# A change to a kernel

A Trainium2 kernel in raw Bass. Each change is traced through the code before it is run; then its result is given, and at the end why.

## The inputs

From the reference program:

~~~python
kernel_name = 'mk_xattn_ffn_d2_seqx_r4_2a03cb'
~~~

The reference program's inputs, by name, type and shape:

~~~text
x: float32 [4, 512, 512]
ctx_2048: float32 [4, 1024, 512]
mask_BxS2_bk0: bool [4, 1024]
L0_xattn_decay: float32 []
L0_xattn_W_in: float32 [512, 512]
L0_xattn_b_in: float32 [512]
L0_xattn_W_out: float32 [512, 512]
L0_xattn_b_out: float32 [512]
L0_xattn_gamma: float32 [512]
L0_xattn_beta: float32 [512]
L0_ffn_SU_ug: float32 [512]
L0_ffn_SU_dp: float32 [2048]
L0_ffn_Wscale_ug: float32 [4096]
L0_ffn_Wscale_dp: float32 [512]
L0_ffn_W_up: float32 [2048, 512]
L0_ffn_W_gate: float32 [2048, 512]
L0_ffn_W_down: float32 [512, 2048]
L1_ffn_gate_kernel: float32 [512, 32]
L1_ffn_gate_proj: float32 [32, 512, 192]
L1_ffn_up_proj: float32 [32, 512, 192]
L1_ffn_down_proj: float32 [32, 192, 512]
~~~

## The kernel

This version passes the check below. Parts that the changes do not touch are left out, as marked.

~~~python
from contextlib import ExitStack
import numpy as np
import concourse.bass as bass
from concourse import mybir
F32 = mybir.dt.float32
F16 = mybir.dt.float16
U8 = mybir.dt.uint8
I32 = mybir.dt.int32
ALU = mybir.AluOpType
ACT = mybir.ActivationFunctionType
AXX = mybir.AxisListType.X
P = 128
B, S, D, T2 = 4, 512, 512, 1024
KC = D // P
TT = S // P
NT = B * TT
INTER = 2048
FC = INTER // P
NE, M, TOPK = 32, 192, 8
# ... lines 20 to 25 left out
NTOK = B * S
NTILE = NTOK * TOPK // P + NE
TABLE = NTILE + 8
LIST = NTOK // P
TW = D + NE
U = 8
# ... lines 32 to 37 left out
W_S = 256.0
U_S = 32.0
# ... lines 40 to 44 left out
NCOL = C_DEC + 1
def wait(eng, sem, value):
    if isinstance(value, int) and value <= 0:
        return
    eng.wait_ge(sem, value)
# ... lines 50 to 56 stand in the diff
        def sb(name, shape, dt):
            return ctx.enter_context(nc.sbuf_tensor(name, shape, dt))
        def sem(name):
            return ctx.enter_context(nc.semaphore(name))
        X = sb("X", [P, NT * D], F32)
        HT = sb("HT", [P, 8192], F32)
        Z = sb("Z", [P, TT, D], F32)
        SUMM = sb("SUMM", [P, B, D], F32)
        ROWS = sb("ROWS", [P, 4, D], F32)
        COLS = sb("COLS", [P, NCOL], F32)
        BIG = sb("BIG", [P, 24576], F32)
        EX = sb("EX", [P, 3072], F32)
        ident = sb("ident", [P, P], F32)
        had = sb("had", [P, 2, P], F16)
        st = sb("st", [P, TT, 6], F32)
        mv = sb("mv", [P, TT, 2], F32)
        sm = sb("sm", [P, 16], F32)
# ... lines 74 to 76 left out
        sT = sb("sT", [P, KC, B], F32)
# ... lines 78 to 83 left out
        tri = sb("tri", [P, 4, P], F16)
# ... lines 85 to 95 left out
        IDC = sb("IDC", [P, 2, TT], I32)
        PS = ctx.enter_context(nc.psum_tensor("PS", [P, 8, 512], F32))
        def f16(t, start, shape):
            n = int(np.prod(shape)) // 2
            v = t[:, start:start + n].bitcast(F16)
            if len(shape) == 2:
                return v.rearrange("p (a b) -> p a b", a=shape[0])
            return v
        def f32(t, start, shape):
            v = t[:, start:start + int(np.prod(shape))]
# ... lines 106 to 125 stand in the diff
        def had_hi(b, k):
            return hid[:, bass.ds((b % 2) * (2 * KC * S) + k * S, S)]
        def had_lo(b, k):
            return hid[:, bass.ds((b % 2) * (2 * KC * S) + (KC + k) * S, S)]
        Z16 = Z[:, :, :].bitcast(F16)
# ... lines 131 to 134 left out
        ah = [f16(EX, 2048 + i * 256, (512,)) for i in range(2)]
        al = [f16(EX, 2560 + i * 256, (512,)) for i in range(2)]
        qh = f16(HT, 0, (KC, 2 * S))
        ql = f16(HT, 2048, (KC, 2 * S))
        cTst = f32(HT, 4096, (KC, T2))
        cTh = [f16(BIG, i * 8192, (KC, T2)) for i in range(2)]
        cTl = [f16(BIG, i * 8192 + 2048, (KC, T2)) for i in range(2)]
        cNh = [f16(BIG, i * 8192 + 4096, (KEYC, D)) for i in range(2)]
        cNl = [f16(BIG, i * 8192 + 6144, (KEYC, D)) for i in range(2)]
        cNst = f32(BIG, 16384, (KEYC, D))
        bias = BIG[:, 20480:24576]
        mask = EX[:, 0:1024].bitcast(U8)
        sc = EX[:, 0:1024]
# ... lines 148 to 154 stand in the diff
        rh = f16(SUMM[:, :, :].rearrange("p b d -> p (b d)"), 0, (KC, S))
        rl = f16(SUMM[:, :, :].rearrange("p b d -> p (b d)"), KC * S // 2, (KC, S))
        we = f16(BIG, 0, (2 * E16,))
        o = E16
        xg = [BIG[:, o + i * TW:o + (i + 1) * TW] for i in range(U)]
        o += U * TW
        yt = [BIG[:, o + i * D:o + (i + 1) * D] for i in range(V)]
        o += V * D
        xh = [f16(BIG, o + i * D // 2, (KC, P)) for i in range(2)]
# ... lines 164 to 181 left out
        CI = ex(2, I32)
        CH = ex(1, F16)
        TWK = ex(4 * TABLE, p=1).rearrange("p (a t) -> p a t", a=4)
        TAB = ex(5 * TABLE, I32, p=1).rearrange("p (a t) -> p a t", a=5)
        TCUM = ex(NE, I32, p=1)
        GIX = ex(U, I32)
        def xt(tile):
# ... lines 189 to 196 stand in the diff
        s_eh, s_el, s_el2, s_eo = sem("expert_half_hi"), sem("expert_half_lo"), sem("expert_rows_lo"), sem("expert_half_stored")
# ... lines 198 to 205 stand in the diff
        s_tr, s_thi, s_tlo, s_hd = (sem(n) for n in (
            "transposed", "transposed_hi", "transposed_lo", "hadamard_done"))
# ... lines 208 to 213 stand in the diff
        s_sc, s_s, s_mx, s_nm, s_p, s_pt, s_pth, s_ptl, s_rc, s_rv, s_rd, s_xr = (sem(n) for n in (
            "scores_product", "scores_ready", "max_ready", "negmax_ready", "probs_ready", "probs_transposed",
            "probs_hi", "probs_lo", "sum_inverted", "sum_scaled", "readout_product", "readout_added"))
        s_nw = sem("inverse_root_step")
        s_gkh, s_gkl, s_rc0 = sem("router_hi"), sem("router_lo"), sem("router_consts")
        s_lg, s_L, s_m8, s_mr, s_sel, s_dif, s_rex, s_gx, s_gs, s_grc, s_G = (sem(n) for n in (
            "logits_product", "logits_ready", "top8_ready", "top8_replaced", "selection_ready", "logits_minus_max",
            "router_exp", "selected_exp", "selected_sum", "selected_inverse", "routing_weights_ready"))
        s_rkp, s_rk, s_ro, s_pos, s_idc, s_ss = (sem(n) for n in (
            "rank_product", "rank_copied", "place_step", "places_ready", "batch_ids_ready", "selected_so_far"))
        s_ids = [sem(f"ids_listed{i}") for i in range(2)]
        s_idu = sem("places_used")
        s_lst, s_zst, s_gst, s_res, s_zr, s_spare, s_idx = (sem(n) for n in (
            "lists_cleared", "tokens_stored", "routing_weights_stored", "residual_stored", "zero_row_ready",
            "spare_rows_cleared", "lists_landed"))
        s_tp, s_tq, s_tab = sem("table_product"), sem("table_step"), sem("tables_ready")
        s_wl = sem("expert_landed")
        s_gi = sem("tile_rows_ready")
        s_xg = [sem(f"tile_gathered{i}") for i in range(U)]
        s_add = [sem(f"tile_added{i}") for i in range(V)]
        s_xt, s_xh, s_xl, s_ug, s_es, s_ea, s_at, s_ah2, s_al2, s_ed, s_y = (sem(n) for n in (
            "tile_transposed", "tile_hi", "tile_lo", "tile_gate_up", "tile_silu", "tile_hidden", "hidden_transposed",
            "hidden_t_hi", "hidden_t_lo", "tile_down", "tile_weighted"))
        block = ctx.enter_context(nc.Block())
        @block.sync
# ... lines 239 to 268 stand in the diff
            def store_half(e, h):
                dst = d_exp[bass.ds(e, 1), :, :].rearrange("a p w -> p (a w)")
                nl = (EH, EL - EH)[h]
                sp.dma_start(dst[:, h * EH:(h + 1) * EH], eoh).then_inc(s_eo, 16)
                sp.dma_start(dst[:, EW + h * EH:EW + h * EH + nl], eol[:, 0:nl]).then_inc(s_eo, 16)
            sp.wait_ge(s_w2l, 4 * FC)
            load_x(TT, NT)
            sp.wait_ge(s_wul, 8)
# ... lines 277 to 286 left out
            def load_keys(b):
                if b:
                    sp.wait_ge(s_ctl, b)
                sp.dma_start(cTst, a_ctxT[b].rearrange("(k p) t -> p k t", p=P)).then_inc(s_cT, 16)
            def load_values(b):
                if b:
                    sp.wait_ge(s_cnl, b)
                sp.dma_start(cNst, a_ctx[b].rearrange("(c p) d -> p c d", p=P)).then_inc(s_cN, 16)
            def store_routed(b):
                rows = d_tok[b * S:(b + 1) * S, :].rearrange("(t p) w -> p t w", p=P)
                sp.wait_ge(s_h, TT * (B + 4 * (b // 2) + 3 + b % 2))
                sp.dma_start(rows[:, :, 0:D], Z[:, :, :]).then_inc(s_zst, 16)
                sp.wait_ge(s_G, b + 1)
                sp.dma_start(rows[:, :, D:TW], G[:, b % 2, :, :]).then_inc(s_gst, 16)
            sp.wait_ge(s_eo, 1 + 64 * NE)
            load_keys(0)
            sp.wait_ge(s_x2, NT)
            sp.dma_start(mask, a_mask).then_inc(s_mask, 16)
# ... lines 305 to 314 left out
            for b in range(B):
                sp.wait_ge(s_xr, TT * (b + 1))
                sp.dma_start(a_out[b * S:(b + 1) * S, :].rearrange("(t p) d -> p t d", p=P),
                             X[:, b * TT * D:(b + 1) * TT * D].rearrange("p (t d) -> p t d", d=D)).then_inc(s_res, 16)
            store_routed(3)
            def load_expert(e, h):
                src = d_exp[bass.ds(e, 1), :, :].rearrange("a p w -> p (a w)")
                sp.dma_start(we[:, h * E16:(h + 1) * E16], src).then_inc(s_wl, 16)
# ... lines 323 to 327 left out
            sp.dma_start(a_out[NTOK:NTOK + P, :], zrow[:, 0:D]).then_inc(s_spare, 16)
            for i in range(2):
                sp.wait_ge(s_ids[i], B // 2 * 16 * TT * TOPK)
            sp.dma_start(IDX[:, 0:NE * LIST], d_list.rearrange("(p c) a -> p (c a)", p=P)).then_inc(s_idx, 16)
# ... lines 332 to 341 left out
        def _(pool):
            pool.iota(spare_rows, pattern=[[0, NE * LIST]], base=NTOK, channel_multiplier=1).then_inc(s_rc0, 1)
            pool.iota(IDS[:, :], pattern=[[P, NT]], base=0, channel_multiplier=1).then_inc(s_rc0, 1)
            pool.iota(EOFF[:, :, :], pattern=[[0, TT], [LIST, NE]], base=1, channel_multiplier=0,
                      allow_small_or_imprecise_dtypes=True).then_inc(s_rc0, 1)
            pool.memset(SELS[:, :], 0.0).then_inc(s_ss, 1)
            pool.sem_inc(s_idu, 1)
            pool.sem_inc(s_eo, 1)
            pool.sem_inc(s_ed, 1)
# ... lines 351 to 356 stand in the diff
                pool.wait_ge(s_wd[s % 3], 16 * (s // 3 + 1))
                src, dst = WA[s % 3], WB
                for n, h in enumerate((1, 2)):
                    i = src.rearrange("p (g t h) d -> p g t (h d)", t=2, h=h)
                    q = dst.rearrange("p (g t h) d -> p g t (h d)", t=2, h=h)
                    if s or n:
                        pool.wait_ge(s_fly, 4 * s + 2 * n)
# ... lines 364 to 370 stand in the diff
            with pool.Fori(0, B // 2) as it:
                for j in range(2):
                    wait_apart(pool, s_pos, it * 2 + (j + 1), s_ppassed)
                    for t in range(TT):
                        for c in range(TOPK):
                            pool.indirect_dma_start(d_list, bass.IndirectOffsetOnAxis(ap=POS[:, j, t, c:c + 1], axis=0),
# ... lines 377 to 382 left out
            pool.iota(IDX[:, NE * LIST:NE * LIST + 1], pattern=[[0, 1]], base=NTOK, channel_multiplier=1).then_inc(s_zr, 1)
# ... lines 384 to 391 left out
            for w in range(V):
                pool.dma_start(yt[w][0:1, :], d_tok[NTOK:NTOK + 1, 0:D]).then_inc(s_add[w], 16)
            def gather(t, u, n):
# ... lines 395 to 397 left out
                pool.tensor_copy(GIX[:, u:u + 1], IDX[:, bass.ds(col, 1)]).then_inc(s_gi, 1)
# ... lines 399 to 401 left out
            def add(t, u):
                first = pool.value_load(TAB[0:1, 4, bass.ds(t, 1)], min_val=0, max_val=NTILE - 1)
                for w in range(V):
                    pool.wait_ge(s_add[w], ((first + (V - 1 - w)) // V) * 16 + 16)
                wait_apart(pool, s_y, t + 1, s_ppassed)
                pool.indirect_dma_start(a_out, bass.IndirectOffsetOnAxis(ap=GIX[:, u:u + 1], axis=0), yt[u % V], None,
                                        compute_op=ALU.add).then_inc(s_add[u % V], 16)
            for t in range(AHEAD):
                gather(t, t, None)
            for u in range(U):
                gather(u + AHEAD, (u + AHEAD) % U, 1 if u + AHEAD >= U else None)
                add(u, u)
            with pool.Fori(1, NTILE // U) as it:
                for u in range(U):
                    t = it * U + u
                    gather(t + AHEAD, (u + AHEAD) % U, it * (U // V) + (u + AHEAD - U) // V + 1)
                    add(t, u)
        @block.scalar
        def _(act):
# ... lines 421 to 427 stand in the diff
                for c in range(FC):
                    act.wait_ge(s_w2p, 4 * s + c // 4 + 1)
                    act.activation(w2h[:, c, s * P:(s + 1) * P], PS[:, 4 + c // 4, (c % 4) * P:(c % 4 + 1) * P], ACT.Copy,
# ... lines 431 to 439 stand in the diff
                if len(dst.shape) == 3:
                    src = src.rearrange("p (a n) -> p a n", n=P)
                act.activation(dst, src, ACT.Copy, scale=scale).then_inc(s_thi, 1)
            def chunk_hi(b, k):
                transposed_hi(b * 4 + (k + 1), uh[k], 2 + k % 2, COLS[:, C_SUG + k:C_SUG + k + 1])
            def hadamard_hi(b, j):
                act.wait_ge(s_hd, b * 4 + (j + 1))
                act.activation(had_hi(b, j), PS[:, 2 + j % 2, :], ACT.Copy).then_inc(s_thi, 1)
            def ffn_chunk(F, f, p):
                act.wait_ge(s_g, F + 1)
                act.activation(gs[p], PS[:, 0, :], ACT.Silu, scale=SG[:, 1, f]).then_inc(s_silu, 1)
                act.wait_ge(s_a, F + 1)
                act.activation(ah[p], af[p], ACT.Copy).then_inc(s_ah, 1)
            def split_half(e, h):
                act.wait_ge(s_est[h], e * 16 + 16)
                act.wait_ge(s_eo, e * 64 + (1 + 32 * h))
                act.activation(eoh, est[h], ACT.Copy, scale=E_S).then_inc(s_eh, 1)
            def ffn_chunks(b, first, last):
                with act.Fori(first // 2, last // 2) as i:
                    for p in range(2):
# ... lines 460 to 466 stand in the diff
            for j in range(KC):
# ... lines 468 to 475 stand in the diff
            fold_hi(3)
            with act.Fori(0, B - 1) as b:
                ffn_chunks(b, 0, FC // 2)
                for f in range(FC // 2, FC):
# ... lines 480 to 487 left out
            def keys_hi(b, p):
                act.wait_ge(s_cT, b * 16 + 16)
                act.activation(cTh[p], cTst, ACT.Copy, scale=C_S).then_inc(s_cth, 1)
            def values_hi(b, p):
                act.wait_ge(s_cN, b * 16 + 16)
                act.activation(cNh[p], cNst, ACT.Copy, scale=C_S).then_inc(s_cnh, 1)
# ... lines 494 to 505 left out
            act.activation(gkh[:, :, :], gk[:, :, :], ACT.Copy, scale=E_S).then_inc(s_gkh, 1)
            act.wait_ge(s_x2, NT)
# ... lines 508 to 533 left out
            def tile_hi(t, p):
                act.wait_ge(s_xt, t + 1)
                act.activation(xh[p], PS[:, p, :].rearrange("p (k n) -> p k n", n=P), ACT.Copy, scale=H_S).then_inc(s_xh, 1)
            def tile_silu(t, p):
                act.wait_ge(s_ug, t + 1)
                act.activation(eg[p], PS[:, 2 + p, 0:M], ACT.Silu, scale=1.0 / (H_S * E_S)).then_inc(s_es, 1)
            def hidden_hi(t, p):
                act.wait_ge(s_at, t + 1)
                act.activation(eah[p], PS[:, 4, 0:2 * P], ACT.Copy).then_inc(s_ah2, 1)
# ... lines 543 to 553 left out
        def _(dve):
            v = nc.vector
            v.memset(ones, 1.0).then_inc(s_pre, 1)
            dve.wait_ge(s_const, 16)
            v.tensor_scalar(SG[:, :, :], COLS[:, C_WU:C_WU + 2 * FC].rearrange("p (a f) -> p a f", a=2),
                            1.0 / (W_S * D ** 0.5), None, ALU.mult).then_inc(s_pre, 1)
            v.tensor_scalar(SDPC[:, :], COLS[:, C_SDP:C_SDP + FC], INTER ** -0.5, None, ALU.mult).then_inc(s_pre, 1)
            dve.wait_ge(s_pre, 3)
            v.tensor_scalar(SG[:, 0, :], SG[:, 0, :], U_S, None, ALU.mult).then_inc(s_pre, 1)
            dve.wait_ge(s_dec, 1)
            v.tensor_tensor_scan(vrow, sm[:, 0:1].to_broadcast([P, T2]), ones, 0.0, ALU.mult, ALU.add)\
                .then_inc(s_pre, 1)
            dve.wait_ge(s_pre, 5)
            v.reduce_sum(sm[:, 1:2], vrow, AXX).then_inc(s_pre, 1)
            dve.wait_ge(s_pre, 6)
# ... lines 569 to 597 stand in the diff
                for c in range(FC):
                    dve.wait_ge(s_w2h, FC * s + 4 * (c // 4 + 1))
                    v.scalar_tensor_tensor(w2l[:, c, s * P:(s + 1) * P], PS[:, 4 + c // 4, (c % 4) * P:(c % 4 + 1) * P],
                                           SDPC[:, c:c + 1], w2h[:, c, s * P:(s + 1) * P], ALU.mult, ALU.subtract)\
                        .then_inc(s_w2l, 1)
# ... lines 603 to 611 stand in the diff
                for t in range(TT):
                    wait_apart(dve, s_bn, n * TT + (t + 1), s_passed)
                    v.bn_aggr(mv[:, t, :], st[:, t, :]).then_inc(s_mv, 1)
                dve.wait_ge(s_mv, n * TT + TT)
            def inverse_root(m):
                steps = m * NEWTON
                var, half, y, work = (nw[:, i, :] for i in range(4))
                v.tensor_scalar(var, mv[:, :, 1], EPS, None, ALU.add).then_inc(s_nw, 1)
                dve.wait_ge(s_nw, steps + 1)
                v.tensor_scalar(work.bitcast(I32), var.bitcast(I32), 1, None, ALU.logical_shift_right).then_inc(s_nw, 1)
                dve.wait_ge(s_nw, steps + 2)
                v.tensor_scalar(y.bitcast(I32), work.bitcast(I32), -1, MAGIC, ALU.mult, ALU.add).then_inc(s_nw, 1)
                v.tensor_scalar(half, var, -0.5, None, ALU.mult).then_inc(s_nw, 1)
                for i in range((NEWTON - 4) // 3):
                    dve.wait_ge(s_nw, steps + (4 + 3 * i))
                    v.tensor_tensor(work, y, half, ALU.mult).then_inc(s_nw, 1)
# ... lines 628 to 630 left out
                    v.scalar_tensor_tensor(y, work, 1.5, y, ALU.add, ALU.mult).then_inc(s_nw, 1)
                dve.wait_ge(s_nw, steps + NEWTON)
            def normalise(q, tile, rstd):
                wait(dve, s_tr, q * 4)
                for t in range(TT):
                    v.tensor_scalar(Z[:, t, :], xt(tile + t), mv[:, t, 0:1], rstd[:, t:t + 1],
                                    ALU.subtract, ALU.mult).then_inc(s_h, 1)
            def mixer_ln(b, stage):
                tile = b * TT
                rstd = nw[:, 2, :]
                if stage == 0:
                    moments(b * 3, lambda t: xt(tile + t))
                elif stage == 1:
                    inverse_root(b * 3)
                    for t in range(TT):
                        v.scalar_tensor_tensor(Z[:, t, :], xt(tile + t), rstd[:, t:t + 1], summ(b), ALU.mult, ALU.add)\
                            .then_inc(s_z, 1)
                elif stage == 2:
                    wait_apart(dve, s_z, b * 16 + 4, s_passed)
                    moments(b * 3 + 1, lambda t: Z[:, t, :])
                elif stage == 3:
                    inverse_root(b * 3 + 1)
                    for t in range(TT):
                        v.scalar_tensor_tensor(Z[:, t, :], Z[:, t, :], mv[:, t, 0:1], ROWS[:, 0, :],
                                               ALU.subtract, ALU.mult).then_inc(s_z, 1)
                    for t in range(TT):
                        v.tensor_tensor(xt(tile + t), xt(tile + t), ROWS[:, 1, :], ALU.add).then_inc(s_z, 1)
                elif stage == 4:
                    for t in range(TT):
                        dve.wait_ge(s_z, b * 16 + (9 + t))
                        v.scalar_tensor_tensor(xt(tile + t), Z[:, t, :], rstd[:, t:t + 1], xt(tile + t),
                                               ALU.mult, ALU.add).then_inc(s_z, 1)
                elif stage == 5:
                    wait_apart(dve, s_z, b * 16 + 16, s_passed)
                    moments(b * 3 + 2, lambda t: xt(tile + t))
                elif stage == 6:
                    inverse_root(b * 3 + 2)
                else:
                    normalise(b, tile, rstd)
            def summ(b):
                return SUMM[:, :, :].rearrange("p b d -> p (b d)")[:, bass.ds(b * D, D)]
            def chunk_lo(b, k):
                dve.wait_ge(s_thi, b * 8 + (k + 1))
                v.scalar_tensor_tensor(ul[k], PS[:, 2 + k % 2, :].rearrange("p (a n) -> p a n", n=P),
                                       COLS[:, C_SUG + k:C_SUG + k + 1], uh[k], ALU.mult, ALU.subtract).then_inc(s_tlo, 1)
            def hadamard_lo(b, j):
                dve.wait_ge(s_thi, b * 8 + (5 + j))
                v.tensor_tensor(had_lo(b, j), PS[:, 2 + j % 2, :], had_hi(b, j), ALU.subtract).then_inc(s_tlo, 1)
            def ffn_chunk(F, f, p):
                dve.wait_ge(s_silu, F + 1)
                dve.wait_ge(s_u, F + 1)
                v.scalar_tensor_tensor(af[p], PS[:, 1, :], SG[:, 0, f], gs[p], ALU.mult, ALU.mult).then_inc(s_a, 1)
                dve.wait_ge(s_ah, F + 1)
                v.tensor_tensor(al[p], af[p], ah[p], ALU.subtract).then_inc(s_al, 1)
            def split_half(e, h):
                dve.wait_ge(s_eh, e * 2 + (h + 1))
                if h == 0:
                    v.scalar_tensor_tensor(eol, est[0], E_S, eoh, ALU.mult, ALU.subtract).then_inc(s_el, 1)
                else:
# ... lines 690 to 693 left out
                    v.scalar_tensor_tensor(eoh[ML:P, nl:EH], est[1][ML:P, nl:EH], E_S, eoh[ML:P, nl:EH],
                                           ALU.mult, ALU.subtract).then_inc(s_el, 1)
            def ffn_chunks(b):
                with dve.Fori(0, FC // 2) as i:
                    for p in range(2):
                        ffn_chunk(b * FC + i * 2 + p, bass.ds(i * 2 + p, 1), p)
                        split_half(b * (FC // 2) + i, p)
# ... lines 701 to 713 stand in the diff
            fold_lo(0)
            for j in range(KC):
# ... lines 716 to 722 stand in the diff
            fold_lo(3)
            dve.wait_ge(s_x, 32)
            with dve.Fori(0, B - 1) as b:
                for f in range(FC):
                    ffn_chunk(b * FC + f, slice(f, f + 1), f % 2)
                    split_half(b * (FC // 2) + f // 2, f % 2)
                    if f < 8:
                        mixer_ln(b + 1, f)
# ... lines 731 to 739 left out
            v.tensor_scalar(bias, mask, 1.0, 1e30, ALU.subtract, ALU.mult).then_inc(s_bias, 1)
# ... lines 741 to 744 left out
            dve.wait_ge(s_x2, NT)
            def keys_lo(b, p):
                dve.wait_ge(s_cth, b + 1)
                v.scalar_tensor_tensor(cTl[p], cTst, C_S, cTh[p], ALU.mult, ALU.subtract).then_inc(s_ctl, 1)
            def values_lo(b, p):
                dve.wait_ge(s_cnh, b + 1)
                v.scalar_tensor_tensor(cNl[p], cNst, C_S, cNh[p], ALU.mult, ALU.subtract).then_inc(s_cnl, 1)
# ... lines 752 to 763 left out
            def readout_add(t, l, b):
# ... lines 765 to 768 left out
                v.tensor_tensor(attn[:, p, 4:5], attn[:, p, 3:4], valid[:, bass.ds(b, 1)], ALU.mult).then_inc(s_rv, 1)
                dve.wait_ge(s_rv, t + 1)
                dve.wait_ge(s_rd, t + 1)
                v.scalar_tensor_tensor(xt(t), PS[:, 6, :], attn[:, p, 4:5], xt(t), ALU.mult, ALU.add).then_inc(s_xr, 1)
            def round_lo(q, k, hi, lo, bank):
                dve.wait_ge(s_thi, q * 4 + (4 * B + k + 1))
                v.scalar_tensor_tensor(lo, PS[:, bank, :], H_S, hi, ALU.mult, ALU.subtract).then_inc(s_tlo, 1)
# ... lines 776 to 779 left out
            def choose(b, j):
# ... lines 781 to 801 left out
                v.scalar_tensor_tensor(G[:, j, :, :], RT[:, 1, :, :], 1.0 / E_S,
                                       RS[:, 1, :].unsqueeze(2).to_broadcast([P, TT, NE]), ALU.mult, ALU.mult).then_inc(s_G, 1)
            def place(b, j, it):
# ... lines 805 to 811 left out
                v.tensor_tensor(RP[:, :], RI[:, 1, :], RI[:, 2, :], ALU.add).then_inc(s_ro, 1)
                dve.wait_ge(s_ro, steps + 3)
                v.tensor_tensor(RP[:, :], RP[:, :], EOFF[:, :, :].rearrange("p t e -> p (t e)"), ALU.add).then_inc(s_ro, 1)
# ... lines 815 to 820 left out
                v.tensor_copy(IDC[:, j, :], IDS[:, bass.ds(b * TT, TT)]).then_inc(s_idc, 1)
                dve.wait_ge(s_idc, b + 1)
                dve.wait_ge(s_ro, steps + (5 + TT))
                v.tensor_scalar(POS[:, j, :, :], M8[:, :, :], -1.0, None, ALU.add).then_inc(s_pos, 1)
                v.reduce_sum(RT[:, 0, 0, :], SEL[:, :, :].rearrange("p t e -> p e t"), AXX).then_inc(s_ro, 1)
                dve.wait_ge(s_ro, steps + (6 + TT))
                v.tensor_tensor(SELS[:, :], SELS[:, :], RT[:, 0, 0, :], ALU.add).then_inc(s_ss, 1)
# ... lines 828 to 830 left out
            v.scalar_tensor_tensor(gkl[:, :, :], gk[:, :, :], E_S, gkh[:, :, :], ALU.mult, ALU.subtract).then_inc(s_gkl, 1)
            with dve.Fori(0, B // 2) as it:
# ... lines 833 to 841 left out
                for l in range(8):
# ... lines 843 to 846 left out
                    v.scalar_tensor_tensor(pTl, PS[:, 4:6, :].rearrange("p b (c n) -> p (b c) n", n=P), P_S, pTh,
                                           ALU.mult, ALU.subtract).then_inc(s_ptl, 1)
# ... lines 849 to 871 left out
            v.tensor_scalar(CI[0:NE, 0:1], PS[0:NE, 0, 0:1], P - 1.0, None, ALU.add).then_inc(s_tq, 1)
# ... lines 873 to 885 left out
            v.tensor_scalar(TAB[:, 1, :], erow, NE - 1.0, 1.0, ALU.min, ALU.add).then_inc(s_tq, 1)
            v.scalar_tensor_tensor(TWK[:, 0, :], erow, float(LIST), trow, ALU.mult, ALU.add).then_inc(s_tq, 1)
            v.tensor_tensor(TWK[:, 2, :], trow, start, ALU.subtract).then_inc(s_tq, 1)
            v.tensor_scalar(TCUM[:, :], PS[0:1, 2, 2 * TABLE:2 * TABLE + NE], 1.0, None, ALU.add).then_inc(s_tq, 1)
# ... lines 890 to 892 left out
            v.tensor_tensor(TWK[:, 1, :], TWK[:, 0, :], start, ALU.subtract).then_inc(s_tq, 1)
# ... lines 894 to 896 left out
            v.tensor_scalar(TAB[:, 3, :], TWK[:, 1, :], float(NE * LIST), None, ALU.min).then_inc(s_tq, 1)
            v.tensor_tensor(TAB[:, 4, :], TWK[:, 3, :], start, ALU.add).then_inc(s_tq, 1)
            dve.wait_ge(s_tq, 18)
            dve.sem_inc(s_tab, 1)
            def tile_lo(t, p):
                dve.wait_ge(s_xh, t + 1)
                v.scalar_tensor_tensor(xl[p], PS[:, p, :].rearrange("p (k n) -> p k n", n=P), H_S, xh[p],
                                       ALU.mult, ALU.subtract).then_inc(s_xl, 1)
            def hidden_lo(t, p):
                dve.wait_ge(s_ah2, t + 1)
                v.tensor_tensor(eal[p], PS[:, 4, 0:2 * P], eah[p], ALU.subtract).then_inc(s_al2, 1)
# ... lines 908 to 912 left out
            def weigh(t, u, n):
# ... lines 914 to 916 left out
                v.tensor_scalar(yt[u % V], PS[:, 5 + u % 2, :], xg[u][:, bass.ds(e + D, 1)], None, ALU.mult).then_inc(s_y, 1)
# ... lines 918 to 928 left out
        def _(pe):
            mm = nc.tensor.matmul
            pe.wait_ge(s_wio, 32)
            pe.wait_ge(s_ttr, B * KC)
# ... lines 933 to 936 left out
            last.then_inc(s_st, 1)
            pe.wait_ge(s_sTb, 1)
            for b in range(B):
                wait(pe, s_summ, b - 1)
                for k in range(KC):
                    last = mm(PS[:, 1 + b % 2, :], sTb[:, k * B + b, :], woutT[:, k, :], start=(k == 0), stop=(k == KC - 1))
                last.then_inc(s_smp, 1)
            def fold(s):
                pe.wait_ge(s_sl, s + 1)
                for g in range(4):
                    wait(pe, s_w2l, FC * (s - 1) + 4 * (g + 1))
# ... lines 948 to 951 left out
                    last.then_inc(s_w2p, 1)
# ... lines 953 to 961 left out
            def hadamard(b, j):
                pe.wait_ge(s_tlo, b * 8 + max(KC, KC + j - 1))
                for i in range(KC):
                    sign = bin(i & j).count("1") % 2
                    mm(PS[:, 2 + j % 2, :], had[:, sign, :], uh[i], start=(i == 0), stop=False)
                    last = mm(PS[:, 2 + j % 2, :], had[:, sign, :], ul[i], start=False, stop=(i == KC - 1))
                last.then_inc(s_hd, 1)
            def three(out, lh, ll, rh, rl, first, last_group):
# ... lines 970 to 988 stand in the diff
                    a, b_ = ah[p][:, t * P:(t + 1) * P], al[p][:, t * P:(t + 1) * P]
                    fs = slice(f, f + 1) if isinstance(f, int) else bass.ds(f, 1)
# ... lines 991 to 1005 stand in the diff
            fold(1)
            for j in range(KC):
                hadamard(0, j)
            fold(2)
# ... lines 1010 to 1016 stand in the diff
                for f in range(FC // 2, FC - 1):
                    if f == 8:
                        pe.wait_ge(s_h, b * TT + 2 * TT)
                    if f in (8, 9):
                        for k in (2 * f - 16, 2 * f - 15):
# ... lines 1022 to 1033 stand in the diff
                if l >= 2:
                    pe.wait_ge(s_s, t - 1)
                if l % 4 == 0:
                    pe.wait_ge(s_ctl, b + 1)
                par = l // 4
                for n in range(2):
                    for k in range(KC):
                        last = three(PS[:, 2 * p + n, :], qh[:, k, l * P:(l + 1) * P], ql[:, k, l * P:(l + 1) * P],
# ... lines 1042 to 1068 left out
            with pe.Fori(0, B // 2) as it:
                q = it * 4 + B
                wait(pe, s_x2, NT)
# ... lines 1072 to 1111 left out
            mm(PS[0:NE, 0, 0:1], SELS[:, :], tri[:, 2, 0:1], start=True, stop=True).then_inc(s_tp, 1)
            pe.wait_ge(s_tq, 3)
            mm(PS[0:NE, 1, 0:1], tri[0:NE, 1, 0:NE], CH[0:NE, 0:1], start=True, stop=True).then_inc(s_tp, 1)
# ... lines 1115 to 1135 left out
            def hidden_transpose(p):
                nc.tensor.transpose(PS[:, 4, 0:P], ea[p][:, 0:P], ident[:, :])
                nc.tensor.transpose(PS[:, 4, P:2 * P], ea[p][:, P:2 * P], ident[:, :]).then_inc(s_at, 1)
# ... lines 1139 to 1150 left out
            landed, at = landing(0), weights_at(0)
            pe.wait_ge(s_wl, landed)
            tile_up(0, 0, at)
            with pe.Fori(0, NTILE // U) as it:
                at = weights_at(it * U)
                for u in range(U):
# ... lines 1157 to 1164 left out
                    at = following
def kernel(x, ctx_2048, mask_BxS2_bk0, L0_xattn_decay, L0_xattn_W_in, L0_xattn_b_in, L0_xattn_W_out,
# ... lines 1167 to 1171 left out
    asc = np.ascontiguousarray
# ... lines 1173 to 1175 left out
    cols = asc(np.concatenate([column(L0_xattn_b_in), column(L0_ffn_SU_ug), column(L0_ffn_SU_dp),
                               column(ws[:INTER]), column(ws[INTER:]),
                               np.broadcast_to(np.reshape(np.asarray(L0_xattn_decay), (1, 1)), (P, 1))], axis=1))
    rows = asc(np.broadcast_to(np.stack([np.asarray(L0_xattn_gamma), np.asarray(L0_xattn_beta),
                                         np.asarray(L0_xattn_b_out), np.asarray(L0_ffn_Wscale_dp)])[None], (P, 4, D)))
    gate, up, down = (np.asarray(a) for a in (L1_ffn_gate_proj, L1_ffn_up_proj, L1_ffn_down_proj))
    gu = np.concatenate([gate, up], axis=2)
    gu = np.reshape(np.transpose(np.reshape(gu, (NE, KC, P, 2 * M)), (0, 2, 1, 3)), (NE, P, KC * 2 * M))
    experts = asc(np.concatenate([gu, down[:, :P], np.concatenate([down[:, P:], down[:, P:]], axis=1)], axis=2))
    h = np.array([[1.0]])
# ... lines 1186 to 1191 stand in the diff
        "ctxT": asc(np.transpose(np.asarray(ctx_2048), (0, 2, 1))),
        "ctx": asc(np.asarray(ctx_2048)),
        "mask": asc(np.broadcast_to(np.reshape(np.asarray(mask_BxS2_bk0), (1, B * T2)), (P, B * T2))),
        "winT": asc(np.asarray(L0_xattn_W_in).T),
# ... lines 1196 to 1203 stand in the diff
        "ident": np.eye(P, dtype=np.float32),
        "had": asc(np.stack([h, -h], axis=1).astype(np.float16)),
        "tri": asc(np.stack([before - np.eye(P), before, np.ones((P, P)), np.eye(P)], axis=1).astype(np.float16)),
    }
    nc = bacc.Bacc("TRN2", target_bir_lowering=False, num_devices=1)
    args = [nc.dram_tensor(f"in_{n}", a.shape, mybir.dt.from_np(a.dtype), kind="ExternalInput").ap() for n, a in arrays.items()]
    split = nc.dram_tensor("split_experts", (NE, P, E16), F16, kind="Internal").ap()
    lists = nc.dram_tensor("token_lists", (P * NE * LIST, 1), I32, kind="Internal").ap()
# ... lines 1212 to 1216 left out
~~~

## The check

Each version is built for the chip and then run in the instruction-level simulator with its race detector on. The run must end, and the outputs must be finite and agree with the reference within bounds. A version can fail by a data race, a semaphore race, a deadlock, NaN or inf, wrong values, a read of memory that it has not written, or a refusal by the build. The simulator fills memory that was never written with NaN and refuses most reads of bytes that still belong to an earlier tile.

## Change 1, to the kernel above

~~~diff
--- before.py
+++ after.py
@@ -50,7 +50,7 @@
 def wait_apart(eng, sem, value, passed):
     eng.wait_ge(sem, value)
     eng.sem_inc(passed, 1)
-def build(nc, a_x, a_ctxT, a_ctx, a_mask, a_winT, a_woutT, a_cols, a_rows, a_wupT, a_wgateT, a_wdT,
+def build(nc, a_x, a_ctxT, a_ctx, a_mask, a_winT, a_woutT, a_cols, a_rows, a_wug, a_wdT,
           a_gk, a_exp, a_ident, a_had, a_tri, d_exp, d_list, d_tok, a_out):
     ctx = ExitStack()
     with ctx:
@@ -106,20 +106,20 @@
             if len(shape) == 2:
                 return v.rearrange("p (a b) -> p a b", a=shape[0])
             return v
-        cxT = [f32(BIG, i * 4096, (KC, T2)) for i in range(2)]
-        winT = f32(BIG, 8192, (KC, D))
-        woutT = f32(BIG, 10240, (KC, D))
-        vrow = BIG[:, 12288:12288 + T2]
-        ones = BIG[:, 13312:13312 + T2]
-        junk = BIG[:, 14336:14336 + T2]
+        cxT = [f32(BIG, i * 4096, (KC, T2)) for i in range(B)]
+        winT = f32(BIG, 16384, (KC, D))
+        woutT = f32(BIG, 18432, (KC, D))
+        vrow = BIG[:, 20480:20480 + T2]
+        ones = BIG[:, 21504:21504 + T2]
+        junk = BIG[:, 22528:22528 + T2]
         sTb = Z[:, :, :].rearrange("p a b -> p (a b)").rearrange("p (i m) -> p i m", m=P)
         WA = [f32(X, TT * D, (FC, P)), f32(X, 2 * TT * D, (FC, P)), f32(HT, 2048, (FC, P))]
         WB = f32(X, 3 * TT * D, (FC, P))
         Sh = f16(EX, 0, (FC, P))
         Sl = f16(EX, 1024, (FC, P))
-        wst = [f32(HT, 4096 + i * 2048, (KC, 512)) for i in range(2)]
-        wh = f16(BIG, 0, (KC, 2 * INTER))
-        wl = f16(BIG, 8192, (KC, 2 * INTER))
+        wug = f16(BIG, 0, (FC // 2, 2 * KC * 512))
+        wst = [f32(HT, 4096, (KC, 512)), f32(HT, 6144, (KC, 512))]
+        wst += [f32(BIG, 8192 + i * 2048, (KC, 512)) for i in range(4)] + wst
         w2h = f16(BIG, 16384, (FC, D))
         w2l = f16(BIG, 20480, (FC, D))
         hid = f16(HT, 0, (2 * 2 * KC * S,))
@@ -148,7 +148,7 @@
         pr = EX[:, 1024:2048]
         pTh = f16(EX, 2048, (KEYC, P))
         pTl = f16(EX, 2560, (KEYC, P))
-        spare_rows = BIG[:, 15360:15360 + NE * LIST].bitcast(I32)
+        spare_rows = BIG[:, 23552:23552 + NE * LIST].bitcast(I32)
         est = [HT[:, 4096 + i * EH:4096 + (i + 1) * EH] for i in range(2)]
         eoh = f16(HT, 4096 + 2 * EH, (EH,))
         eol = f16(HT, 4096 + 2 * EH + EH // 2, (EH,))
@@ -189,8 +189,8 @@
             return X[:, bass.ds(tile * D, D)]
         s_const, s_rows, s_wio, s_x, s_gk, s_mask, s_out = (sem(n) for n in (
             "const_landed", "rows_landed", "mixer_weights_landed", "x_landed", "router_landed", "mask_landed", "out_landed"))
-        s_cx = [sem(f"mixer_context_landed{i}") for i in range(2)]
-        s_ws = [sem(f"ffn_weights_landed{i}") for i in range(2)]
+        s_cx = [sem(f"mixer_context_landed{i}") for i in range(B)]
+        s_ws = [sem(f"ffn_weights_landed{i}") for i in range(FC // 2)]
         s_wd = [sem(f"down_slice_landed{i}") for i in range(3)]
         s_cT, s_cN = sem("keys_landed"), sem("values_landed")
         s_est = [sem(f"expert_half_landed{i}") for i in range(2)]
@@ -198,8 +198,8 @@
         s_dec, s_pre = sem("decay_gate_ready"), sem("mixer_step")
         s_ttr, s_st, s_sT, s_sTb, s_smp, s_summ = (sem(n) for n in (
             "context_summed", "states_product", "states_ready", "states_spread", "summary_product", "summary_ready"))
-        s_fly, s_wsc, s_sh, s_sl, s_w2p, s_w2h, s_w2l = (sem(n) for n in (
-            "butterfly_done", "down_scaled", "down_split_hi", "down_split_lo", "down_product", "down_hi", "down_lo"))
+        s_fly, s_sh, s_sl, s_w2p, s_w2h, s_w2l = (sem(n) for n in (
+            "butterfly_done", "down_split_hi", "down_split_lo", "down_product", "down_hi", "down_lo"))
         s_wuh, s_wul = sem("ffn_weights_hi"), sem("ffn_weights_lo")
         s_bn, s_mv = sem("ln_stats"), sem("ln_moments")
         s_z, s_h = sem("mixer_ln_step"), sem("normalised")
@@ -208,6 +208,7 @@
         s_g, s_u, s_silu, s_a, s_ah, s_al, s_dn, s_x2 = (sem(n) for n in (
             "gate_product", "up_product", "silu_ready", "hidden_ready", "hidden_hi", "hidden_lo",
             "down_used_hidden", "ffn_added"))
+        s_y2 = sem("ffn_scaled")
         s_passed, s_ppassed, s_spassed = sem("wait_passed"), sem("pool_wait_passed"), sem("sync_wait_passed")
         s_bias, s_val = sem("bias_ready"), sem("valid_ready")
         s_cth, s_ctl, s_cnh, s_cnl = (sem(n) for n in ("keys_hi", "keys_lo", "values_hi", "values_lo"))
@@ -239,30 +240,26 @@
         def _(sp):
             sp.dma_start(COLS[:, :], a_cols).then_inc(s_const, 16)
             for b in range(B):
-                if b >= 2:
-                    sp.wait_ge(s_ttr, (b - 1) * KC)
-                sp.dma_start(cxT[b % 2], a_ctxT[b].rearrange("(k p) t -> p k t", p=P)).then_inc(s_cx[b % 2], 16)
-                if b == 1:
-                    sp.dma_start(winT, a_winT.rearrange("(k p) e -> p k e", p=P)).then_inc(s_wio, 16)
-                    sp.dma_start(woutT, a_woutT.rearrange("(k p) e -> p k e", p=P)).then_inc(s_wio, 16)
-                    sp.dma_start(ROWS[:, :, :], a_rows).then_inc(s_rows, 16)
-                    sp.dma_start(ident[:, :], a_ident).then_inc(s_rows, 16)
-                    sp.dma_start(had[:, :, :], a_had).then_inc(s_rows, 16)
-                    sp.dma_start(tri[:, :, :], a_tri).then_inc(s_rows, 16)
+                sp.dma_start(cxT[b], a_ctxT[b].rearrange("(k p) t -> p k t", p=P)).then_inc(s_cx[b], 16)
+            sp.dma_start(winT, a_winT.rearrange("(k p) e -> p k e", p=P)).then_inc(s_wio, 16)
+            sp.dma_start(woutT, a_woutT.rearrange("(k p) e -> p k e", p=P)).then_inc(s_wio, 16)
             def load_x(first, last):
                 sp.dma_start(X[:, first * D:last * D].rearrange("p (t d) -> p t d", d=D),
                              a_x[first * P:last * P, :].rearrange("(t p) d -> p t d", p=P)).then_inc(s_x, 16)
             load_x(0, TT)
+            sp.dma_start(ROWS[:, :, :], a_rows).then_inc(s_rows, 16)
+            sp.dma_start(ident[:, :], a_ident).then_inc(s_rows, 16)
+            sp.dma_start(had[:, :, :], a_had).then_inc(s_rows, 16)
+            sp.dma_start(tri[:, :, :], a_tri).then_inc(s_rows, 16)
             sp.wait_ge(s_rc0, 1)
             sp.dma_start(d_list.rearrange("(p c) a -> p (c a)", p=P), spare_rows).then_inc(s_lst, 16)
             sp.dma_start(gk[:, :, :], a_gk.rearrange("(k p) e -> p k e", p=P)).then_inc(s_gk, 16)
-            up = a_wupT.rearrange("(k p) f -> p k f", p=P)
-            gate = a_wgateT.rearrange("(k p) f -> p k f", p=P)
-            for c in range(8):
-                if c >= 2:
-                    sp.wait_ge(s_wul, c - 1)
-                src = (up, gate)[c % 2]
-                sp.dma_start(wst[c % 2], src[:, :, (c // 2) * 512:(c // 2 + 1) * 512]).then_inc(s_ws[c % 2], 16)
+            for c in range(FC // 2):
+                if c == 2:
+                    sp.wait_ge(s_ttr, B * KC)
+                if c >= 6:
+                    sp.wait_ge(s_wul, c - 5)
+                sp.dma_start(wst[c], a_wug[c].rearrange("p (k f) -> p k f", k=KC)).then_inc(s_ws[c], 16)
             def load_half(e, h):
                 src = a_exp[bass.ds(e, 1), :, h * EH:(h + 1) * EH].rearrange("a p w -> p (a w)")
                 sp.dma_start(est[h], src).then_inc(s_est[h], 16)
@@ -351,6 +348,7 @@
             def load_slice(s):
                 pool.dma_start(WA[s % 3], a_wdT[:, s * P:(s + 1) * P].rearrange("(c p) d -> p c d", p=P))\
                     .then_inc(s_wd[s % 3], 16)
+            pool.wait_ge(s_wio, 32)
             for s in range(3):
                 load_slice(s)
             for s in range(4):
@@ -364,7 +362,7 @@
                     pool.tensor_tensor(q[:, :, 0, :], i[:, :, 0, :], i[:, :, 1, :], ALU.add).then_inc(s_fly, 1)
                     pool.tensor_tensor(q[:, :, 1, :], i[:, :, 0, :], i[:, :, 1, :], ALU.subtract).then_inc(s_fly, 1)
                     src, dst = dst, src
-                if s == 1:
+                if s == 2:
                     pool.wait_ge(s_sl, 1)
                     load_slice(3)
             pool.wait_ge(s_lst, 16)
@@ -421,7 +419,7 @@
             act.wait_ge(s_const, 16)
             act.activation(sm[:, 0:1], COLS[:, C_DEC:C_DEC + 1], ACT.Sigmoid).then_inc(s_dec, 1)
             def fold_split_hi(s):
-                act.wait_ge(s_wsc, s + 1)
+                act.wait_ge(s_fly, 4 * (s + 1))
                 wait(act, s_w2p, 4 * s)
                 act.activation(Sh, WA[s % 3], ACT.Copy, scale=W_S).then_inc(s_sh, 1)
             def fold_hi(s):
@@ -431,9 +429,9 @@
                                    scale=SDPC[:, c:c + 1]).then_inc(s_w2h, 1)
             def ffn_weights_hi(first, last):
                 for c in range(first, last):
-                    act.wait_ge(s_ws[c % 2], 16 * (c // 2 + 1))
-                    o = (c % 2) * INTER + (c // 2) * 512
-                    act.activation(wh[:, :, o:o + 512], wst[c % 2], ACT.Copy, scale=W_S).then_inc(s_wuh, 1)
+                    act.wait_ge(s_ws[c], 16)
+                    act.activation(wug[:, c, 0:KC * 512], wst[c].rearrange("p k f -> p (k f)"), ACT.Copy, scale=W_S)\
+                        .then_inc(s_wuh, 1)
             def transposed_hi(count, dst, bank, scale):
                 act.wait_ge(s_tr, count)
                 src = PS[:, bank, :]
@@ -460,7 +458,10 @@
                         ffn_chunk(b * FC + i * 2 + p, bass.ds(i * 2 + p, 1), p)
                         split_half(b * (FC // 2) + i, p)
             fold_split_hi(0)
+            act.wait_ge(s_summ, B)
+            act.wait_ge(s_lst, 16)
             fold_hi(0)
+            ffn_weights_hi(0, 2)
             fold_split_hi(1)
             for k in range(KC):
                 chunk_hi(0, k)
@@ -468,8 +469,7 @@
                 hadamard_hi(0, j)
             fold_hi(1)
             fold_split_hi(2)
-            act.wait_ge(s_lst, 16)
-            ffn_weights_hi(0, 4)
+            ffn_weights_hi(2, 4)
             fold_split_hi(3)
             fold_hi(2)
             ffn_weights_hi(4, 8)
@@ -569,29 +569,13 @@
             v.tensor_scalar(sm[:, 2:2 + KC], COLS[:, C_BIN:C_BIN + KC], sm[:, 1:2], 1.0 / T2, ALU.mult, ALU.mult)\
                 .then_inc(s_pre, 1)
             for b in range(B):
-                dve.wait_ge(s_cx[b % 2], 16 * (b // 2 + 1))
+                dve.wait_ge(s_cx[b], 16)
                 for k in range(KC):
                     if b or k:
                         dve.wait_ge(s_ttr, b * KC + k)
-                    v.tensor_tensor_reduce(out=junk, in0=cxT[b % 2][:, k, :], in1=vrow[:, ::-1], scale=1.0, scalar=0.0,
+                    v.tensor_tensor_reduce(out=junk, in0=cxT[b][:, k, :], in1=vrow[:, ::-1], scale=1.0, scalar=0.0,
                                            op0=ALU.mult, op1=ALU.add, accum_out=cm[:, k, b:b + 1]).then_inc(s_ttr, 1)
-            dve.wait_ge(s_st, 1)
-            dve.wait_ge(s_pre, 7)
-            for k in range(KC):
-                v.tensor_scalar(sT[:, k, :], PS[:, 0, k * B:(k + 1) * B], 1.0 / T2, sm[:, 2 + k:3 + k],
-                                ALU.mult, ALU.add).then_inc(s_sT, 1)
-            dve.wait_ge(s_rows, 64)
-            dve.wait_ge(s_sT, KC)
-            v.tensor_copy(sTb, sT[:, :, :].rearrange("p k b -> p (k b)").unsqueeze(2).to_broadcast([P, KC * B, P]))\
-                .then_inc(s_sTb, 1)
-            for b in range(B):
-                dve.wait_ge(s_smp, b + 1)
-                v.tensor_tensor(SUMM[:, b, :], PS[:, 1 + b % 2, :], ROWS[:, 2, :], ALU.add).then_inc(s_summ, 1)
             def fold_split_lo(s):
-                dve.wait_ge(s_fly, 4 * (s + 1))
-                v.tensor_tensor(WA[s % 3], WA[s % 3], ROWS[:, 3, s * P:(s + 1) * P].unsqueeze(1).to_broadcast([P, FC, P]),
-                                ALU.mult).then_inc(s_wsc, 1)
-                dve.wait_ge(s_wsc, s + 1)
                 dve.wait_ge(s_sh, s + 1)
                 v.scalar_tensor_tensor(Sl, WA[s % 3], W_S, Sh, ALU.mult, ALU.subtract).then_inc(s_sl, 1)
             def fold_lo(s):
@@ -603,9 +587,8 @@
             def ffn_weights_lo(first, last):
                 for c in range(first, last):
                     dve.wait_ge(s_wuh, c + 1)
-                    o = (c % 2) * INTER + (c // 2) * 512
-                    v.scalar_tensor_tensor(wl[:, :, o:o + 512], wst[c % 2], W_S, wh[:, :, o:o + 512],
-                                           ALU.mult, ALU.subtract).then_inc(s_wul, 1)
+                    v.scalar_tensor_tensor(wug[:, c, KC * 512:2 * KC * 512], wst[c].rearrange("p k f -> p (k f)"), W_S,
+                                           wug[:, c, 0:KC * 512], ALU.mult, ALU.subtract).then_inc(s_wul, 1)
             def moments(n, src):
                 for t in range(TT):
                     v.bn_stats(st[:, t, :], src(t)).then_inc(s_bn, 1)
@@ -701,13 +684,32 @@
             def ffn_add(b):
                 dve.wait_ge(s_dn, b * FC + FC)
                 for t in range(TT):
-                    v.scalar_tensor_tensor(xt(b * TT + t), PS[:, 4 + t, :], 1.0 / (U_S * W_S), xt(b * TT + t),
-                                           ALU.mult, ALU.add).then_inc(s_x2, 1)
+                    v.scalar_tensor_tensor(Z[:, t, :], PS[:, 4 + t, :], 1.0 / (U_S * W_S), ROWS[:, 3, :], ALU.mult, ALU.mult)\
+                        .then_inc(s_y2, 1)
+                for t in range(TT):
+                    dve.wait_ge(s_y2, b * TT + (t + 1))
+                    v.tensor_tensor(xt(b * TT + t), xt(b * TT + t), Z[:, t, :], ALU.add).then_inc(s_x2, 1)
+            dve.wait_ge(s_x, 16)
+            mixer_ln(0, 0)
+            dve.wait_ge(s_st, 1)
+            dve.wait_ge(s_pre, 7)
+            for k in range(KC):
+                v.tensor_scalar(sT[:, k, :], PS[:, 0, k * B:(k + 1) * B], 1.0 / T2, sm[:, 2 + k:3 + k],
+                                ALU.mult, ALU.add).then_inc(s_sT, 1)
+            dve.wait_ge(s_rows, 64)
+            dve.wait_ge(s_sT, KC)
+            v.tensor_copy(sTb, sT[:, :, :].rearrange("p k b -> p (k b)").unsqueeze(2).to_broadcast([P, KC * B, P]))\
+                .then_inc(s_sTb, 1)
+            for b in range(B):
+                dve.wait_ge(s_smp, b + 1)
+                v.tensor_tensor(SUMM[:, b, :], PS[:, 1 + b % 2, :], ROWS[:, 2, :], ALU.add).then_inc(s_summ, 1)
+            dve.wait_ge(s_summ, B)
+            for stage in range(1, 4):
+                mixer_ln(0, stage)
             fold_split_lo(0)
-            dve.wait_ge(s_x, 16)
-            dve.wait_ge(s_summ, B)
-            for stage in range(8):
+            for stage in range(4, 8):
                 mixer_ln(0, stage)
+            ffn_weights_lo(0, 2)
             fold_split_lo(1)
             for k in range(KC):
                 chunk_lo(0, k)
@@ -716,7 +718,7 @@
                 hadamard_lo(0, j)
             fold_split_lo(2)
             fold_lo(1)
-            ffn_weights_lo(0, 4)
+            ffn_weights_lo(2, 4)
             fold_split_lo(3)
             fold_lo(2)
             ffn_weights_lo(4, 8)
@@ -970,19 +972,19 @@
                 mm(out, lh, rh, start=first, stop=False)
                 mm(out, lh, rl, start=False, stop=False)
                 return mm(out, ll, rh, start=False, stop=last_group)
-            def cols(t, k, at):
-                if isinstance(at, int):
-                    return t[:, k, at:at + P]
-                return t[:, k, bass.ds(at, P)]
-            def up_gate(F, b, f):
+            def up_gate(F, b, pair, p):
                 for half, done, read in ((1, s_g, s_silu), (0, s_u, s_a)):
                     if not isinstance(F, int) or F:
                         pe.wait_ge(read, F)
                     for k in range(KC):
-                        at = f * P + half * INTER
-                        last = three(PS[:, 1 - half, :], cols(wh, k, at), cols(wl, k, at), had_hi(b, k), had_lo(b, k),
-                                     k == 0, k == KC - 1)
+                        at = k * 512 + (half * 2 + p) * P
+                        wh, wl = (wug_cols(pair, at + i * KC * 512) for i in range(2))
+                        last = three(PS[:, 1 - half, :], wh, wl, had_hi(b, k), had_lo(b, k), k == 0, k == KC - 1)
                     last.then_inc(done, 1)
+            def wug_cols(pair, at):
+                if isinstance(pair, int):
+                    return wug[:, pair, at:at + P]
+                return wug[:, :, :].rearrange("p c f -> p (c f)")[:, bass.ds(pair * (2 * KC * 512) + at, P)]
             def down(F, f, p, first, end):
                 pe.wait_ge(s_al, F + 1)
                 for t in range(TT):
@@ -991,15 +993,16 @@
                     rh, rl = w2h[:, fs, :].rearrange("p a d -> p (a d)"), w2l[:, fs, :].rearrange("p a d -> p (a d)")
                     last = three(PS[:, 4 + t, :], a, b_, rh, rl, first, end)
                 last.then_inc(s_dn, 1)
-            def ffn_step(b, f, p, first=False):
-                up_gate(b * FC + f + 1, b, f + 1)
+            def ffn_step(b, i, p, first=False):
+                f = i * 2 + p
+                up_gate(b * FC + f + 1, b, i + p, 1 - p)
                 down(b * FC + f, f, p, first, False)
             def ffn_steps(b, last):
                 for p in range(2):
-                    ffn_step(b, p, p, p == 0)
+                    ffn_step(b, 0, p, p == 0)
                 with pe.Fori(1, last // 2) as i:
                     for p in range(2):
-                        ffn_step(b, i * 2 + p, p)
+                        ffn_step(b, i, p)
             pe.wait_ge(s_rows, 64)
             fold(0)
             transposes(0, 0, 2)
@@ -1010,7 +1013,7 @@
             fold(3)
             pe.wait_ge(s_tlo, 2 * KC)
             pe.wait_ge(s_wul, 8)
-            up_gate(0, 0, 0)
+            up_gate(0, 0, 0, 0)
             pe.wait_ge(s_w2l, 4 * FC)
             with pe.Fori(0, B - 1) as b:
                 ffn_steps(b, FC // 2)
@@ -1022,12 +1025,12 @@
                             transpose_chunk(b * 8 + 8, k, 2)
                     if f >= 11:
                         hadamard(b + 1, f - 11)
-                    ffn_step(b, f, f % 2)
+                    ffn_step(b, f // 2, f % 2)
                 pe.wait_ge(s_tlo, b * 8 + (8 + 2 * KC))
-                up_gate(b * FC + FC, b + 1, 0)
+                up_gate(b * FC + FC, b + 1, 0, 0)
                 down(b * FC + FC - 1, FC - 1, 1, False, True)
             ffn_steps(B - 1, FC - 2)
-            ffn_step(B - 1, FC - 2, 0)
+            ffn_step(B - 1, FC // 2 - 1, 0)
             down(B * FC - 1, FC - 1, 1, False, True)
             def scores(t, l, b):
                 p = l % 2
@@ -1186,6 +1189,8 @@
     while h.shape[0] < P:
         h = np.block([[h, h], [h, -h]])
     before = np.triu(np.ones((P, P)))
+    wug = [np.reshape(np.asarray(w).T, (KC, P, FC // 2, 2 * P)) for w in (L0_ffn_W_up, L0_ffn_W_gate)]
+    wug = asc(np.reshape(np.transpose(np.concatenate(wug, axis=3), (2, 1, 0, 3)), (FC // 2, P, KC * 4 * P)))
     xin = np.asarray(x)
     arrays = {
         "x": asc(np.reshape(xin, (B * S, D))),
@@ -1196,8 +1201,7 @@
         "woutT": asc(np.asarray(L0_xattn_W_out).T),
         "cols": cols,
         "rows": rows,
-        "wupT": asc(np.asarray(L0_ffn_W_up).T),
-        "wgateT": asc(np.asarray(L0_ffn_W_gate).T),
+        "wug": wug,
         "wdT": asc(np.asarray(L0_ffn_W_down).T),
         "gk": asc(np.asarray(L1_ffn_gate_kernel)),
         "experts": experts,
~~~

### Trace

1. The diff, hunk by hunk.
 - `build` takes `a_wug` in place of `a_wupT, a_wgateT`.
 - BIG layout: `cxT` gets four slots at 0, 4096, 8192, 12288. `winT` moves to 16384, `woutT` to 18432, `vrow`/`ones`/`junk` to 20480/21504/22528. `wug` replaces `wh`/`wl` at 0..16384. `wst` gets 8 entries: HT 4096, HT 6144, BIG 8192/10240/12288/14336, then all six again.
 - `spare_rows` moves to 23552.
 - `s_cx` grows to B and `s_ws` to 8; `s_wsc` goes, `s_y2` is new.
 - SP: load order, no context waits, new weight waits. Pool: a wait on `s_wio`, and slice 3 reload at `s == 2`.
 - ACT: `fold_split_hi` waits `s_fly`; `ffn_weights_hi` split 0-2, 2-4, 4-8.
 - DVE: no ROWS[3] scaling in the fold; `ffn_add` goes through Z; mixer blocks reordered.
 - PE: `up_gate` takes pair and p. Host: `wug` array.

2. Sizes. `wug` is (8, 4096) fp16: 8·4096/2 = 16384 words, so BIG 0..16384; `w2h` starts at 16384, takes 16·512/2 = 4096 words to 20480, and `w2l` reaches 24576. `spare_rows` is 32·16 = 512 words, 23552..24064, just past `junk`, which ends at 23552. `LIST` = 2048/128 = 16. BIG, HT and EX keep their sizes. Space is unchanged.

3. `wst` indexing: `wst += [...] + wst` evaluates the right side first, with `wst` still two entries. The total is 2+4+2 = 8: indices 0,1 HT; 2..5 BIG 8192..16384; 6,7 HT again. Step 1 said "all six again"; only the two HT entries repeat. Loads at c=6,7 wait `s_wul` >= 1,2, so low halves 0 and 1 are done reading HT. That closes.

4. Do the BIG staging slots overlap `wug`? Chunk c occupies words c·2048..(c+1)·2048. `wst[2]` at 8192 is chunk 4's place; `wst[3]` is chunk 5's, `wst[4]` chunk 6's, `wst[5]` chunk 7's. Chunk 4 is written by ACT from `wst[4]` (12288) into 8192..10240, which is `wst[2]`; the reader of `wst[2]` is low half 2, `s_wul` = 3. Chunk 5 (10240) is written over `wst[3]`, read last by low half 3. Chunk 6 goes over 12288 = `wst[4]`, read by low half 4. Chunk 7 over 14336 = `wst[5]`, read by low half 5. What holds ACT back?
 ACT runs `ffn_weights_hi(2, 4)`, `fold_split_hi(3)`, `fold_hi(2)`, `ffn_weights_hi(4, 8)`. `fold_hi(2)` waits `s_w2p` >= 9..12; PE `fold(2)` waits `s_sl` >= 3 and `s_w2l` >= 16+4(g+1). DVE does `fold_split_lo(2)`, `fold_lo(1)`, `ffn_weights_lo(2, 4)`, `fold_split_lo(3)`. `fold_split_hi(3)` waits `s_fly` >= 16 and `s_w2p` >= 12. PE's fold(2) needs `s_w2l` >= 32 from `fold_lo(1)`, which precedes `ffn_weights_lo(2,4)` on DVE. So nothing here makes ACT wait for low 2 by semaphore. Continue: Pool's slice 3 fly needs `s_wd`, reload only after `s_sl` >= 1. No link to `s_wul`.

5. Test the ACT chunk 4 write: `act.wait_ge(s_ws[4], 16)`. The load of `wst[4]` is issued at c=4 with no `s_wul` wait. Chunk 4 high then writes BIG 8192..9216 and reads `wst[4]`. The chunk row is 2·KC·512 = 4096 halves: high half is words 8192..9216, low half 9216..10240. The earlier reader of 8192..9216 is DVE low 2 (`wst[2]`). Is it ordered before ACT high 4? ACT's `fold_hi(2)` waits only `s_w2p`, for s=2: `4*2 + c//4 + 1` = 9..12. PE's fold(2) increments follow `s_sl` >= 3 and `s_w2l` up to 32. None includes low 2. But `fold_hi(2)` follows `fold_split_hi(3)`, which waits `s_w2p` >= 12 too, and `s_fly` >= 16.
 Pool for s=3 waits `s_wd[0]` >= 32 and, from the printed `if s or n`, `s_fly`; the omitted lines 364-370 are shown as context in the diff and hold no other wait in the slice loop beyond `s == 2`: `s_sl` >= 1. WB is overwritten only by Pool. So no link there.

6. The `Sh`/`Sl` pair: `fold_split_lo(3)` on DVE waits `s_sh` >= 4, after ACT's `fold_split_hi(3)`. DVE: low 2, low 3, then `fold_split_lo(3)`. ACT after `fold_split_hi(3)` does `fold_hi(2)`, whose waits were already met, then `ffn_weights_hi(4,8)`. Low 2 and low 3 wait only `s_wuh` >= 3 and 4. So ACT may run 16 small activations while DVE runs low 2, low 3.

7. Does c=6,7's landing help? `s_ws[6]` waits for a load after `s_wul` >= 1: only low 0. Chunk 6 writes 12288 = `wst[4]`, whose reader low 4 waits `s_wuh` >= 5. ACT goes high 4, high 5, high 6 with `s_ws[6]` >= 16 only. That load follows `s_wul` >= 1, early. DVE low 4 comes after `fold_split_lo(3)` and `fold_lo(2)` (waits `s_w2h`, then 16 operations). ACT high 6 overwrites `wst[4]`'s first half, 12288..13312, without any wait on `s_wul`. DVE low 4 reads 12288..14336 as `wst[4]`.

8. Is there some other path from DVE low 4 to ACT high 6? Within `ffn_weights_hi` the only wait is `act.wait_ge(s_ws[c], 16)`. For c=6, the SP wait is `s_wul` >= 1; for c=7, >= 2. SP's queue issues c=2..5 earlier. None reaches `s_wul` >= 5. And high 6 also follows high 5, which waits `s_ws[5]`. So nothing orders high 6's write after low 4's read. The same holds for high 7 over `wst[5]`, read by low 5. On timing, ACT finishes high 4 and 5 at about 2048 elements, near 2 µs each; DVE is still in `fold_lo(2)`, which cannot start its groups until `fold_hi(2)` is through, then low 4. A 2048-element low is about 2 µs too, after 16 fold operations. ACT reaches high 6 some 4 µs after `fold_hi(2)`, so the low 4 read is likely to overlap or follow the overwrite. Finding: an unordered write against a read in BIG.

9. Remaining places. SP c=2 waits `s_ttr` >= 16, so `cxT` slots 2 and 3 are free before `wst[2]`. ACT high 0 writes BIG 0..1024 after `s_summ`, itself after all `s_ttr`. `fold_hi(0)` writes `w2h` over `winT`/`woutT`: the wait on `s_summ` >= 4 covers both products. `w2l` low at DVE covers `vrow`, `junk` and `spare_rows`; DVE follows `s_w2h`, which follows ACT's `s_lst` >= 16. Closed.

10. Z: `sTb` is written in Z before `mixer_ln(0, 1)`; DVE waits `s_summ` >= 4, after PE read it. `mixer_ln(0,0)` reads `X` and writes only `st`/`mv`. Pool now waits `s_wio` >= 32 before loading WA into X; X tiles 4..15 are separate from `load_x(0, TT)`. Slice 3 reloads WA[0], read by ACT then DVE, guarded by `s_sl` >= 1. `ffn_add` writes Z: `mixer_ln(b+1)` normalised Z is read by transposes before `hadamard(b+1)`, and `s_dn` at b·16+16 comes from PE after them. Values: scaling by ROWS[3] after the product equals scaling W_down's rows. The host layout puts up in columns 0..255 and gate in 256..511 of each k block; `(half * 2 + p) * P` matches. Deadlock: DVE's `ffn_weights_lo(0, 2)` needs ACT after `fold_hi(0)`, which needs `fold_split_lo(0)` earlier on DVE; consistent.

11. Weighing: the certain missing order is ACT high 4..7 over the BIG staging slots read by DVE low 2..5. It is present whatever the timing, and the race detector meets it before any output is compared; wrong low halves would be the later effect. The forecast is a data race.

Verdict before the run: it fails with a data race (chance of passing: 6 in 100).

### Result

The version failed with a data race.

~~~text
RaceCondition: Single-core race (core 0)
WRITE(BIG) without proper synchronization with prior op READ(BIG) which is DVE instruction #177, but this WRITE is only synchronized with DVE instructions through #176.
Prior Instruction I-2882 : DVE TensorScalarPtr wait:S[ffn_weights_hi]>=3 out=[dt.float16@BIG_set+10240:[[49152, 128], [1, 2048]]] in=[dt.float32@BIG_set+8192:[[24576, 128], [1, 2048]], 256, dt.float16@BIG_set+8192:[[49152, 128], [1, 2048]]] op0=AluOpType.mult reverse0=False op1=AluOpType.subtract reverse1=False apply_transpose=False is_tensor_scalar_addr=False is_scalar_tensor_tensor=True is_tensor_tensor_scan=False negate_second_output=False  update:S[ffn_weights_lo]++1
Current Instruction I-1964 : ACT Activation wait:S[ffn_weights_landed4]>=16 out=[dt.float16@BIG_set+16384:[[49152, 128], [1, 2048]]] in=[dt.float32@BIG_set+12288:[[24576, 128], [1, 2048]], 0, 256, 0] func=ActivationFunctionType.Copy  update:S[ffn_weights_hi]++1
~~~

## Trying a fix

Steps 4 and 5 found it: I-2882 is low half 2 (`ffn_weights_hi` >= 3), reading `wst[2]` at BIG word 8192; I-1964 is high half 4, writing half-element 16384, the same word, behind `ffn_weights_landed4` alone. The repair must order highs 4 to 7 after lows 2 to 5.

~~~diff
--- before.py
+++ after.py
@@ -431,4 +431,6 @@
                 for c in range(first, last):
                     act.wait_ge(s_ws[c], 16)
+                    if c >= 4:
+                        act.wait_ge(s_wul, c - 1)
                     act.activation(wug[:, c, 0:KC * 512], wst[c].rearrange("p k f -> p (k f)"), ACT.Copy, scale=W_S)\
                         .then_inc(s_wuh, 1)
~~~

High half c now waits for c - 1 low halves, thus for low c - 2, the last reader of the slot it overwrites; low c follows through `s_wuh`. No cycle arises: lows 2 and 3 need highs already issued, lows 4 and 5 need `fold_hi(2)` and highs 4 and 5. No memory is added. The remaining risk is a second fault, in the reuse of Z by `ffn_add` or in left-out lines. Chance of passing: 85 in 100.

The patched version passed the check.

The pass confirms that the waits of 3, 4, 5 and 6 low halves order chunks 4 to 7 and that no deadlock follows; the patched version was not run on a chip. The patch cures the fault with no more order than the shared words need. It gives up letting ACT run ahead: high half 6 now waits until DVE is through `fold_lo(2)` and low half 4. The new layout stays.

## Why change 1 failed

The deciding rule is the message's: a write must be synchronized with another engine's earlier read of the same bytes. A wait on the landing of chunk 4's own load says nothing about that read, since SP issues the load without waiting for low half 2. Before the change `wst` lay in HT, apart from `wh` and `wl` in BIG, so no high half could overwrite a staging slot. A chip could be harmed too: the Trainium skill's architecture page says that engines run in parallel, ordered only by semaphores.

The trace in hindsight. The forecast of a data race was right. Steps 4 and 5 decided it by matching chunk 4's words with `wst[2]` and finding no path from low half 2.

Step 1, "all six again": only the two HT entries repeat, as step 3 corrected.

Step 4, "into 8192..10240": ACT writes only the high half of chunk 4, words 8192 to 9216, as step 5 corrected; DVE writes the rest.

Step 5, "WB is overwritten only by Pool": SP's `load_x(TT, NT)` writes those words of `X` too, but only after `s_w2l` reaches `4 * FC`, so the step's conclusion stands.

Step 8, "cannot start its groups until `fold_hi(2)` is through": `fold_lo(2)` waits `s_w2h` at 36, 40, 44 and 48, so its first group may start after four activations.

Step 10, "loading WA into X": `WA[2]` is at HT 2048.

Step 10's order of `ffn_add` against the transposes rests partly on left-out lines; the patched version passed with that code unchanged. The message shows chunk 4 alone. That chunks 5 to 7 lacked the same order follows from the code, and the patched version's waits cover them.

To carry over. When staging slots move into the tail of the buffer that the staged data fills, match each chunk's destination words with the slot it overwrites, and find the wait that orders the other engine's last read of that slot before the write. A wait on the chunk's own load supplies it only if that load was itself issued behind a wait or an explicit drain that covers the read.
